# A change to a kernel

A Trainium2 kernel in raw Bass. Each change is traced through the code before it is run; then its result is given, and at the end why.

## The inputs

From the reference program:

~~~python
kernel_name = 'mk_conv_preact_d2_conv_nhwc64_81653b'
_drawn_inputs = setup_inputs
def setup_inputs(seed: int = 0):
    np.random.seed(seed)
    _w = jnp.asarray
    def _rec_inputs():
        import jax
        import jax.numpy as jnp
        _gk = jax.random.key(seed)
        x = -0.000125 + 0.9999 * jax.random.normal(jax.random.fold_in(_gk, 1), (8, 256, 256, 64), jnp.float32)
        return x
    x = _rec_inputs()
    def _L0_conv_setup():
        import jax, jax.numpy as jnp
        import numpy as np
        B, H, W, C = (8, 256, 256, 64)
        M1, M2 = (32, 32)
        SCALE = 1.0 / (C * C)
        def _compl_mul2d(inp, weights):
            return jnp.einsum('bxyi,ioxy->bxyo', inp, weights)
        key = jax.random.key(seed)
        ku, k1, k2, k3, k4 = jax.random.split(key, 5)
        u = jax.random.normal(ku, (B, H, W, C), dtype=jnp.float32)
        wshape = (C, C, M1, M2)
        w_pos_r = SCALE * jax.random.normal(k1, wshape, dtype=jnp.float32)
        w_pos_i = SCALE * jax.random.normal(k2, wshape, dtype=jnp.float32)
        w_neg_r = SCALE * jax.random.normal(k3, wshape, dtype=jnp.float32)
        w_neg_i = SCALE * jax.random.normal(k4, wshape, dtype=jnp.float32)
        return {'u': u, 'w_pos_r': w_pos_r, 'w_pos_i': w_pos_i, 'w_neg_r': w_neg_r, 'w_neg_i': w_neg_i}
    _L0_conv_all = _L0_conv_setup()
    _L0_conv_in = {k: v for k, v in _L0_conv_all.items() if k in ('w_pos_r', 'w_pos_i', 'w_neg_r', 'w_neg_i', )}
    del _L0_conv_all
    def _L1_conv_setup():
        import jax, jax.numpy as jnp
        import numpy as np
        from jax import lax
        N, H, W, C_IN = (16, 112, 112, 64)
        C_OUT, KSIZE, STRIDE, PAD = (64, 3, 1, 1)
        key = jax.random.key(seed)
        kx, kw = jax.random.split(key)
        x = jax.random.normal(kx, (N, H, W, C_IN), dtype=jnp.float32)
        fan_in = KSIZE * KSIZE * C_IN
        fan_out = KSIZE * KSIZE * C_OUT
        std = np.sqrt(2.0 / (fan_in + fan_out)).astype(np.float32)
        kernels = jax.random.normal(kw, (C_OUT, KSIZE, KSIZE, C_IN), dtype=jnp.float32) * std
        return {'x': x, 'kernels': kernels, 'mode': 0}
    _L1_conv_all = _L1_conv_setup()
    _L1_conv_in = {k: v for k, v in _L1_conv_all.items() if k in ('kernels', )}
    del _L1_conv_all
    return {
        "x": x,
        "L0_conv_w_pos_r": _L0_conv_in["w_pos_r"],
        "L0_conv_w_pos_i": _L0_conv_in["w_pos_i"],
        "L0_conv_w_neg_r": _L0_conv_in["w_neg_r"],
        "L0_conv_w_neg_i": _L0_conv_in["w_neg_i"],
        "L1_conv_kernels": _L1_conv_in["kernels"],
    }
def setup_inputs(seed=0):
    import zlib
    import numpy as np
    out = dict(_drawn_inputs(seed))
    spreads = {}
    factors = {'L0_conv_w_pos_r': 64.0,
     'L0_conv_w_pos_i': 64.0,
     'L0_conv_w_neg_r': 64.0,
     'L0_conv_w_neg_i': 64.0}
    for name, (base, spread) in spreads.items():
        noise = np.random.default_rng([zlib.crc32(name.encode()), seed]).standard_normal(out[name].shape)
        drawn = base * np.exp(spread * noise) if base else spread * noise
        out[name] = jnp.asarray(drawn.astype(out[name].dtype))
    for name, factor in factors.items():
        out[name] = (out[name] * factor).astype(out[name].dtype)
    return out
~~~

## The kernel

This version passes the check below. Parts that the changes do not touch are left out, as marked.

~~~python
import numpy as np
import concourse.bass as bass
from concourse import mybir
from contextlib import ExitStack
F32 = mybir.dt.float32
F32R = mybir.dt.float32r
F16 = mybir.dt.float16
ALU = mybir.AluOpType
ACT = mybir.ActivationFunctionType
AX = mybir.AxisListType
P = 128
B, H, W, C = 8, 256, 256, 64
NKX, NKY = 64, 32
NPIX = H * W
GRP = 2
NORM = float(GRP * NPIX)
EPS = 1e-5
RC = 16
CPI = H // RC
NCH = B * CPI
GIVEN = 1
KC = 4
MC = KC * NKY
WSCALE = 8192.0
CW = {}
# ... lines 26 to 30 left out
NCONST = _at
def constants():
    cst = np.zeros((P, NCONST), np.float64)
    def put(name, a):
        cst[:, CW[name][0]:CW[name][1]] = np.asarray(a).reshape(P, -1)
# ... lines 36 to 55 left out
    same = (k % C) // GRP == (m % C) // GRP
# ... lines 57 to 65 left out
    def __init__(self, eng, sem, before, steps):
        self.eng, self.sem, self.before, self.steps, self.n = eng, sem, before, steps, 0
    def __call__(self, ins):
        self.start(ins)
        self.settle()
    def start(self, ins):
        self.n += 1
        ins.then_inc(self.sem, 1)
    def settle(self):
        self.eng.wait_ge(self.sem, self.before + self.n)
    def end(self):
        assert self.n == self.steps, self.n
def program(nc, x, w_pos_r, w_pos_i, w_neg_r, w_neg_i, ker, cst_in, out):
    modes_x = nc.dram_tensor("modes_x", [B, P, NKX * NKY], F32, kind="Internal").ap()
    modes_o = nc.dram_tensor("modes_o", [2, B, NKX, NKY * C], F32, kind="Internal").ap()
    with ExitStack() as ctx:
        sb = lambda name, shape, dt=F32: ctx.enter_context(nc.sbuf_tensor(name, shape, dt))
        sem = lambda name: ctx.enter_context(nc.semaphore(name))
        ps = ctx.enter_context(nc.psum_tensor("ps", [P, 8, 512], F32))
        cst = sb("cst", [P, NCONST])
        con = lambda name: cst[:, CW[name][0]:CW[name][1]]
# ... lines 87 to 97 left out
        with ExitStack() as ctx_am:
            room = ctx_am.enter_context(nc.sbuf_tensor("room", [P, 2 * C * MC], F32))
            late = ctx_am.enter_context(nc.sbuf_tensor("late", [P, 2 * C * MC], F32))
            xs = ctx_am.enter_context(nc.sbuf_tensor("m_x", [P, 2, B, MC], F32))
            xc = ctx_am.enter_context(nc.sbuf_tensor("a_xc", [P, NKX, NKY], F32))
            w_first = [ctx_am.enter_context(nc.semaphore(f"w_in{u}")) for u in range(2)]
            xs_in = [ctx_am.enter_context(nc.semaphore(f"xs_in{u}")) for u in range(2)]
            xc_stored = ctx_am.enter_context(nc.semaphore("xc_stored"))
# ... lines 106 to 108 left out
def setup(nc, cst_in, ker, ps, cst, con, ones, halves, taps, w_sq, fi_hi, fi_lo):
    with ExitStack() as ctx:
        kw = ctx.enter_context(nc.sbuf_tensor("kw", [C, 9, 2, C], F32))
        w_part = ctx.enter_context(nc.sbuf_tensor("w_part", [P, 1], F32))
        w_junk = ctx.enter_context(nc.sbuf_tensor("w_junk", [P, 3 * 4 * C], F32))
        raw = ctx.enter_context(nc.sbuf_tensor("raw_taps", [P, 3, 4 * C], F32))
        sem = lambda name: ctx.enter_context(nc.semaphore(name))
# ... lines 116 to 119 left out
        def _(sync):
            sync.dma_start(cst[:, :], cst_in).then_inc(consts_in, 16)
            for r in range(2):
                sync.dma_start(kw[:, :, r, :], ker.rearrange("o y x i -> o (y x) i")).then_inc(kernels_in, 16)
        @block.tensor
        def _(pe):
            pe.wait_ge(consts_in, 16)
            pe.wait_ge(kernels_in, 32)
            ident64 = con("ident")[0:C, 0:C]
            for tap in range(9):
                last = nc.tensor.transpose(ps[:, tap // 8, (tap % 8) * C:(tap % 8 + 1) * C],
                                           kw[:, tap, :, :].rearrange("o r i -> o (r i)"), ident64)
            last.then_inc(turned, 1)
            pe.wait_ge(squared, 1)
            pe.wait_ge(filled, 2)
            nc.tensor.matmul(ps[:, 2, 0:1], halves[:, :], w_part[:, :], start=True, stop=True).then_inc(summed, 1)
        @block.vector
        def _(dve):
# ... lines 138 to 156 left out
            dve.wait_ge(squared, 2)
            nc.vector.tensor_tensor(raw[:, 0, :], raw[:, 0, :], raw[:, 2, :], ALU.add).then_inc(filled, 1)
            dve.wait_ge(filled, 5)
            nc.vector.tensor_scalar(raw[:, 0, :], raw[:, 0, :], 0.5, None, ALU.mult).then_inc(filled, 1)
# ... lines 161 to 163 left out
            dve.wait_ge(consts_in, 16)
            nc.vector.tensor_copy(fi_hi[:, :], con("fi")).then_inc(split, 1)
            dve.wait_ge(split, 1)
            nc.vector.tensor_tensor(fi_lo[:, :], con("fi"), fi_hi[:, :].bitcast(F32), ALU.subtract)
            dve.wait_ge(summed, 1)
            nc.vector.tensor_copy(w_sq[:, :], ps[:, 2, 0:1])
def weight_pairs(w_pair):
    return [w.rearrange("i o (m k) y -> m i o (k y)", k=2 * KC) for w in w_pair]
def phase_a(nc, x, w_pos, modes_x, ps, con, con_in, ident, ones, mean0, dev0, room, late, xs, xc, w_first, xs_in, xc_stored):
    NX = 8
    CB = 4
    CG = 16
    KB = 8
    NTR, NHG, NKB = C // CB, C // CG, NKY // KB
    FIRST = 2
    POOL_ADDS = (4, 6, 9, 11, 14)
    DVE_SUMS = tuple(n for n in range(CPI) if n != FIRST and n not in POOL_ADDS)
    NDS, NPA = len(DVE_SUMS), len(POOL_ADDS)
    HDFT_AT = (1, 3, 6, 9)
    TURN_AT = (10, 11, 12, 13)
    SUMS_AT = 15
    RED_AT = 1
    x_v = x.rearrange("b (n r) (p j) c -> (b n) p r (j c)", r=RC, j=2)
    with ExitStack() as ctx:
        sb = lambda name, shape, dt=F32: ctx.enter_context(nc.sbuf_tensor(name, shape, dt))
        sem = lambda name: ctx.enter_context(nc.semaphore(name))
# ... lines 190 to 212 left out
        STATS = 6
        fw = con("fw").rearrange("p (j k) -> p j k", j=2)
        fh = con("fh").rearrange("p (g f k) -> p g f k", g=2, f=2)
        def late_free(eng):
            eng.wait_ge(turned, B * NTR + GIVEN)
            eng.wait_ge(sq_summed, B * NDS + GIVEN)
            eng.wait_ge(acc_summed, B + GIVEN)
        @block.sync
        def _(sync):
            def load(n, u):
                for half in (slice(0, RC // 2), slice(RC // 2, RC)):
                    sync.dma_start(xt[:, u, half, :], x_v[n][:, half]).then_inc(x_in[u], 16)
            for u in range(NX):
                load(u, u)
# ... lines 227 to 239 left out
        def _(pe):
            def over_h(b, q):
                pe.wait_ge(gh_even, b * (NTR // 2) + NTR // 2)
                pe.wait_ge(gh_odd, b * (NTR // 2) + NTR // 2)
                pe.wait_ge(xh_evac, b * NHG + (q + 1))
                pe.wait_ge(xc_ready, b + GIVEN)
                for n, (g, f) in enumerate(((0, 0), (0, 1), (1, 0), (1, 1))):
                    lo = 64 * g + 32 * f
                    last = nc.tensor.matmul(ps[:, 6 + q % 2, :], fh[:, g, f, :],
                                            gh[:, CG * q:CG * (q + 1), lo:lo + NKY], start=(n == 0), stop=(n == 3))
                last.then_inc(hdft_done, 1)
            def turn_modes(b, q, shared):
                if shared and q >= 2:
                    pe.wait_ge(xc_half, q - 1)
                pe.wait_ge(xh_evac, b * NHG + (NHG + 2))
                pe.wait_ge(xc_evac, b * NKB + (q + 1))
                for i in range(KB // 2):
                    ky = KB * q + 2 * i
                    last = nc.tensor.transpose(ps[:, 2 + q % 2, i * P:(i + 1) * P],
                                               xh[:, ky:ky + 2, :].rearrange("p y c -> p (y c)"), ident)
                last.then_inc(mode_turned, 1)
            def sums(b, shared):
                if shared:
                    pe.wait_ge(xc_half, NKB)
                pe.wait_ge(xc_evac, b * NKB + (NKB + 2))
                pe.wait_ge(red_ready, b + 1 + GIVEN)
                nc.tensor.matmul(ps[:, 6, 0:1], red4[:, :, :, :].rearrange("p a g e -> p (a g e)"),
                                 ones[:, 0:1], start=True, stop=True)
                nc.tensor.matmul(ps[:, 6, 1:2], con("pair_re"), xc[:, 0, 0:1],
                                 start=True, stop=True).then_inc(sums_done, 1)
            def rest(b, n, shared=False):
                if n in HDFT_AT:
                    over_h(b, HDFT_AT.index(n))
                if n in TURN_AT:
                    turn_modes(b, TURN_AT.index(n), shared)
                if n == SUMS_AT:
                    sums(b, shared)
# ... lines 277 to 302 left out
            def take_modes(b, q, parities=(0, 1)):
                if q == 0:
                    act.wait_ge(xc_stored, b * 16 + 16)
                act.wait_ge(mode_turned, b * NKB + (q + 1) + GIVEN)
                bank = ps[:, 2 + q % 2, :].rearrange("p (y f k) -> p f k y", y=KB // 2, f=2)
                for f in range(2):
                    for e in parities:
                        last = nc.scalar.activation(xc[C * f:C * f + C, :, KB * q + e:KB * (q + 1):2],
                                                    bank[C * e:C * e + C, f, :, :], ACT.Copy)
                last.then_inc(xc_evac, 1)
# ... lines 313 to 348 left out
        def _(dve):
            def sum_chunk(b, n):
                if n in DVE_SUMS:
                    k = DVE_SUMS.index(n)
                    dve.wait_ge(sq_done, b * CPI + (n + 1))
                    if k == 0:
                        dve.wait_ge(totalled, b + GIVEN)
                    nc.vector.tensor_reduce(red[:, k, :], sq[:, k % 2, :].rearrange("p (m g e) -> p g m e", g=C // GRP, e=GRP),
                                            AX.XY, ALU.add).then_inc(sq_summed, 1)
            def sum_acc(b):
                dve.wait_ge(sq_pool_added, b * NPA + NPA + GIVEN)
                nc.vector.tensor_reduce(red[:, NDS, :], acc[:, :].rearrange("p (m g e) -> p g m e", g=C // GRP, e=GRP),
                                        AX.XY, ALU.add).then_inc(acc_summed, 1)
            def group(b):
                dve.wait_ge(acc_summed, b + 1 + GIVEN)
                dve.wait_ge(sq_summed, b * NDS + NDS + GIVEN)
                dve.wait_ge(sums_done, b + GIVEN)
                nc.vector.tensor_reduce(tot[:, :], red[:, :, :].rearrange("p n g -> p g n"), AX.X, ALU.add).then_inc(totalled, 1)
                dve.wait_ge(totalled, b + 1 + GIVEN)
                for a in range(2):
                    last = nc.vector.tensor_copy(red4[:, a, :, :], tot[:, :].unsqueeze(2).broadcast_to([P, C // GRP, GRP]))
                last.then_inc(red_ready, 1)
            def take_h(b, q):
                if q == 0:
                    dve.wait_ge(mode_turned, b * NKB + GIVEN)
                dve.wait_ge(hdft_done, b * NHG + (q + 1) + GIVEN)
                nc.vector.tensor_copy(xh[:, :, CG * q:CG * (q + 1)],
                                      ps[:, 6 + q % 2, :].rearrange("p (c y) -> p y c", c=CG)).then_inc(xh_evac, 1)
            def take_odd_modes(b, q):
                if q == 0:
                    dve.wait_ge(xc_stored, b * 16 + 16)
                dve.wait_ge(mode_turned, b * NKB + (q + 1) + GIVEN)
                bank = ps[:, 2 + q % 2, :].rearrange("p (y f k) -> p f k y", y=KB // 2, f=2)
                for f in range(2):
                    last = nc.vector.tensor_copy(xc[C * f:C * f + C, :, KB * q + 1:KB * (q + 1):2], bank[C:P, f, :, :])
                last.then_inc(xc_half, 1)
# ... lines 385 to 395 left out
            def rest(b, n):
                if n == RED_AT:
                    sum_acc(b)
                    group(b)
                if n - 1 in HDFT_AT:
                    take_h(b, HDFT_AT.index(n - 1))
# ... lines 402 to 432 left out
        @block.gpsimd
        def _(pool):
            def adds(b):
                for k, n in enumerate(POOL_ADDS):
                    pool.wait_ge(sq_done, b * CPI + (n + 1))
                    pool.wait_ge(sq_pool_added, b * NPA + k + GIVEN)
                    nc.gpsimd.tensor_tensor(acc[:, :], acc[:, :], sq[:, 2, :], ALU.add).then_inc(sq_pool_added, 1)
            def store(b):
                pool.wait_ge(xc_ready, b + 1 + GIVEN)
                pool.dma_start(modes_x[b], xc[:, :, :].rearrange("p k y -> p (k y)")).then_inc(xc_stored, 16)
            pool.dma_start(seed[:, :], con_in).then_inc(xc_stored, 16)
            adds(0)
            with pool.Fori(1, B) as b:
                adds(b)
                store(b - 1)
            pool.wait_ge(xc_stored, B * 16)
            for u in range(2):
                pool.dma_start(xs[:, u, 0:B - 1, :], xs_v[u][:, 0:B - 1, :]).then_inc(xs_in[u], 16)
            store(B - 1)
def phase_m(nc, w_pos, w_neg, modes_x, modes_o, ps, con, con_in, dev0, room, late, xs, xc, w_first, xs_in, xc_stored):
    NM = NKX // KC
    NW = 4
    TQ = 4
    KT = NKY // TQ
    with ExitStack() as ctx:
        sb = lambda name, shape, dt=F32: ctx.enter_context(nc.sbuf_tensor(name, shape, dt))
        sem = lambda name: ctx.enter_context(nc.semaphore(name))
# ... lines 460 to 473 left out
        NJ = NM // 2
        HALF = NJ // 2
        def part_of(j, ri):
            return wt[j % 2][C * ri:C * ri + C, :, :], w_v[j // HALF][ri][j % HALF]
        @block.sync
        def _(sync):
            for j in range(2, NJ):
                sync.wait_ge(o_done, (2 * j - 3) * KC + (2 * KC + GIVEN))
                sync.dma_start(*part_of(j, 0)).then_inc(w_in[j % 2], 16)
# ... lines 483 to 513 left out
            step(nc.vector.tensor_scalar(rstd[:, 1, :], rstd[:, 0, :], con("sgn"), None, ALU.mult))
# ... lines 515 to 532 left out
        def _(act):
            act.wait_ge(var_ready, 1)
            nc.scalar.activation(rstd[:, 4, :], rstd[:, 3, :], ACT.Sqrt).then_inc(sqrt_done, 1)
            for n in range(NM):
                u = n % 2
                act.wait_ge(o_stored[u], n // 2 * 64 + 16)
                for k in range(KC):
                    act.wait_ge(o_done, KC * n + (k + 1 + KC) + GIVEN)
                    nc.scalar.activation(ot[:, u, k, :], ps[:, KC * u + k, :], ACT.Copy).then_inc(o_evac, 1)
                if u == 1 and n // 2 + 2 < NJ:
                    act.dma_start(*part_of(n // 2 + 2, 1)).then_inc(w_in[n // 2 % 2], 16)
        @block.gpsimd
        def _(pool):
            def load_x(n):
                pool.dma_start(xs[:, n % 2, 0:B - 1, :], xs_v[n][:, 0:B - 1, :]).then_inc(xs_in[n % 2], 16)
            def store(n):
                u = n % 2
                pool.wait_ge(o_evac, KC * n + (KC + 8))
                for tq in range(TQ):
                    pool.dma_start(o_v[n, tq], ot[32 * tq:32 * tq + 2 * B, u, :, :]).then_inc(o_stored[u], 16)
            for u in range(2):
                pool.dma_start(seed[:, u, :], con_in).then_inc(o_stored[u], 16)
            nc.gpsimd.memset(st[:, :, :, 2 * B:], 0.0).then_inc(st_cleared, 1)
            for n in range(NM):
                if n + 2 < NM:
                    pool.wait_ge(xs_read, n + 1)
                    load_x(n + 2)
                store(n)
            for u in range(2):
                pool.wait_ge(o_stored[u], NM // 2 * 64 + 16)
            pool.wait_ge(xc_stored, B * 16 + 16)
def phase_b(nc, x, out, modes_x, modes_o, ps, con, con_in, ident, ones, halves, taps, w_sq, mean0, dev0, fi_hi, fi_lo):
    RB = 8
    NB = H // RB
    NBLK = B * NB
    OB = 2
    NY = H // 4
    NG = B * NY
    NXC = H // RC
    XU = 3
    RING = 16
    ZW = W + 2
    PH = P
    PARTS = (2, 3, 0, 1)
    NP = len(PARTS)
    NV = NP - 1
    NOT = NKY // 8
    NHB = 8
    NTB = 2 * NHB
    CT = C // (2 * NHB)
    HH = H // 2
    NF = 3
    Y0, S0, CV = 0, 2, 4
    x_v = x.rearrange("b (n r) (p j) c -> b n p j r c", r=RC, j=2)
    out_v = out.rearrange("b (n r) (p j) c -> b n p r (j c)", r=RB, j=2)
    with ExitStack() as ctx:
        sb = lambda name, shape, dt=F32: ctx.enter_context(nc.sbuf_tensor(name, shape, dt))
        sem = lambda name: ctx.enter_context(nc.semaphore(name))
        om = [sb(f"b_om{i}", [P, NKY, C]) for i in range(2)]
        xm = sb("b_xm", [P, NKX, NKY])
        oc = sb("b_oc", [P, NKX, NKY])
        th = sb("b_th", [P, H, C], F32R)
        xt = sb("b_xt", [P, XU, 2, RC, C])
        ob = sb("b_ob", [P, OB, RB, 2 * C])
        vb = sb("b_vb", [P, 4, 2, NP, PH])
        zh = sb("b_zh", [P, RING, NP, PH], F16)
        zl = sb("b_zl", [P, RING, NP, PH], F16)
        wh = [sb(f"b_wh{i}", [P, NP, 4, C], F16) for i in range(2)]
        wl = [sb(f"b_wl{i}", [P, NP, 4, C], F16) for i in range(2)]
        m1 = sb("b_m1", [P, RB * C])
        wc = sb("b_wc", [P, 2, C])
        diag = sb("b_diag", [P, C])
        mrow = [sb(f"b_mrow{i}", [P, C]) for i in range(2)]
        yb = sb("b_yb", [P, 2, 2, ZW])
        sc = sb("b_sc", [P, 56])
        seed = sb("b_seed", [1, OB, 8])
        col = {n: sc[:, i:i + 1] for i, n in enumerate(
            ("part", "dc", "mean", "mean_d", "var", "sd", "sigma", "w1", "w2", "fro", "froot", "f", "sigma_f",
             "rstd0", "rstd1", "inv_f0", "inv_f1", "neg_inv_f0", "neg_inv_f1"))}
        of = lambda name, bn: col[f"{name}{bn % 2}"]
        terms = sb("b_terms", [P, 2, 11])
        eh = con("eh").rearrange("p (f h) -> p f h", f=2)
        om_in, xm_in = sem("om_in"), sem("xm_in")
        x_in = [sem(f"bx_in{u}") for u in range(XU)]
        oc_turned, oc_evac, oc_first = sem("oc_turned"), sem("oc_evac"), sem("oc_first")
        squares_done, part_ready, group_done, var_ready, sd_ready = map(sem, ("squares_done", "part_ready", "group_done", "b_var_ready", "sd_ready"))
        sig_done, fro_ready, froot_ready = map(sem, ("sig_done", "fro_ready", "froot_ready"))
        mean_ready, mrow_done, om_fixed, next_ready = map(sem, ("mean_ready", "mrow_done", "om_fixed", "next_ready"))
        f_ready, next_wh_ready, wc_made = sem("f_ready"), sem("next_wh_ready"), sem("wc_made")
        t_done, t_hi, t_lo = map(sem, ("t_done", "t_hi", "t_lo"))
        y_done, y_evac, v_sum, v_diff = map(sem, ("y_done", "y_evac", "v_sum", "v_diff"))
        m1_evac, m1_ready = sem("m1_evac"), sem("m1_ready")
        z_hi, z_lo, conv_done, out_evac = map(sem, ("z_hi", "z_lo", "conv_done", "out_evac"))
        out_stored = [sem(f"out_stored{u}") for u in range(OB)]
        bstep, cleared = sem("bstep"), sem("cleared")
        block = ctx.enter_context(nc.Block())
        YG = 8
        YE = 2
        SLOT = 4
        CG = NP + 1
        STEPS = 30
        banks_at = lambda k: [g for g in (2 * k + NF, 2 * k + NF + 1) if g < NG]
        TB0 = 6
        t_slot = lambda bn, hf, q: q % TB0 if bn == 0 and hf == 0 else q % 2
        LOAD_XM, LOAD_OM, TURN = (0, 5), (2, 3), (8, 9, 10, 11)
        GROUP, NORMS, ROOT_SD, ROOT_FRO, HIGH_W = 15, 18, 18, 20, 29
        PIECES_AT = (9, 10, 11, 12, 13, 14, 16, 17, 19, 28, 29, 30, 31)
        T_LATER = 20
        def t_bank_at(k):
            b, kb = divmod(k, NB)
            if kb < NHB:
                return b, 1, kb
            if T_LATER <= kb < T_LATER + NHB and b + 1 < B:
                return b + 1, 0, kb - T_LATER
            return None
        def next_image_at(k, whens):
            b, kb = divmod(k, NB)
            return whens.index(kb) if b + 1 < B and kb in whens else None
        @block.sync
        def _(sync):
            def load_x(m):
                for j in range(2):
                    sync.dma_start(xt[:, m % XU, j, :, :], x_v[m // NXC, m % NXC][:, j]).then_inc(x_in[m % XU], 16)
            for u in range(OB):
                sync.dma_start(seed[:, u, :], con_in).then_inc(out_stored[u], 16)
            sync.wait_ge(om_in, 32)
            for m in range(XU):
                load_x(m)
            for k in range(NBLK):
                if k % 2 == 0 and k // 2 + XU < B * NXC:
                    sync.wait_ge(y_done, 2 * k + 4 + YG)
                    load_x(k // 2 + XU)
                sync.wait_ge(out_evac, NV * (k + 1) + NV)
                sync.dma_start(out_v[k // NB, k % NB], ob[:, k % OB, :, :]).then_inc(out_stored[k % OB], 16)
            for u in range(OB):
                sync.wait_ge(out_stored[u], NBLK // OB * 16 + 16)
        @block.tensor
        def _(pe):
            def turn_modes(bn, q):
                if q == 0:
                    pe.wait_ge(om_in, bn * 32 + 32)
                    pe.wait_ge(t_lo, bn * NTB + GIVEN)
                if q >= 2:
                    pe.wait_ge(squares_done, bn * NOT + (q - 1))
                for i in range(4):
                    ky = 8 * q + 2 * i
                    last = nc.tensor.transpose(ps[:, S0 + q % 2, i * P:(i + 1) * P],
                                               om[bn % 2][:, ky:ky + 2, :].rearrange("p y c -> p (y c)"), ident)
                last.then_inc(oc_turned, 1)
            def group_sums(bn):
                pe.wait_ge(part_ready, bn + 1 + GIVEN)
                pe.wait_ge(squares_done, bn * NOT + NOT)
                nc.tensor.matmul(ps[:, S0, 0:1], con("pair_all"), col["part"], start=True, stop=True)
                nc.tensor.matmul(ps[:, S0, 1:2], con("pair_re"), col["dc"], start=True, stop=True).then_inc(group_done, 1)
            def norm_sums(bn):
                pe.wait_ge(var_ready, bn + 1)
                nc.tensor.matmul(ps[:, S0, 2:3], halves[:, :], col["var"], start=True, stop=True).then_inc(sig_done, 1)
                pe.wait_ge(mean_ready, bn + 1)
                nc.tensor.matmul(ps[:, S0 + 1, 0:C], ones[:, :], diag[:, :], start=True, stop=True).then_inc(mrow_done, 1)
            def t_bank(bn, hf, q):
                if hf == 0 and q == 0:
                    pe.wait_ge(om_fixed, bn + 1)
                    pe.wait_ge(fro_ready, bn + 1)
                first = bn == 0 and hf == 0
                if first and q >= TB0:
                    pe.wait_ge(t_lo, q - TB0 + 1 + GIVEN)
                if not first and (hf == 1 or q >= 2):
                    pe.wait_ge(t_lo, bn * NTB + (hf * NHB + q - 1) + GIVEN)
                for i in range(CT):
                    for half in range(2):
                        c = CT * q + i + half * (C // 2)
                        for f in range(2):
                            lo = 64 * half + 32 * f
                            last = nc.tensor.matmul(ps[lo:lo + NKY, S0 + t_slot(bn, hf, q), i * HH:(i + 1) * HH],
                                                    om[bn % 2][:, :, c], eh[:, f, hf * HH:(hf + 1) * HH],
                                                    start=True, stop=True)
                last.then_inc(t_done, 1)
            def y_pixels(g):
                m = g // 4
                if g % 4 == 0:
                    pe.wait_ge(x_in[m % XU], m // XU * 32 + 32)
                pe.wait_ge(y_evac, g + 1)
                pe.wait_ge(v_sum, g - 1 + SLOT)
                bank = Y0 + g % 2
                for k in range(2):
                    r = (g % 4) * 4 + 2 * k
                    for jj in range(2):
                        j = 1 - jj
                        nc.tensor.matmul(ps[:, bank, k * W + jj * P:k * W + (jj + 1) * P],
                                         xt[:, m % XU, j, r:r + 2, :].rearrange("p r c -> p (r c)"), ident, is_transpose=True,
                                         start=(k == 0 and jj == 0), stop=False, skip_group_check=True)
            def y_waves(g):
                b, n = divmod(g, NY)
                if n % (NY // 2) == 0:
                    pe.wait_ge(t_lo, b * NTB + (NHB + n // (NY // 2) * NHB) + GIVEN)
                bank = Y0 + g % 2
                for k in range(2):
                    r = 4 * n + 2 * k
                    for f in (fi_hi, fi_lo):
                        last = nc.tensor.matmul(ps[:, bank, k * W:(k + 1) * W],
                                                th[:, r:r + 2, :].rearrange("p r c -> p (r c)"), f[:, :],
                                                start=False, stop=(f is fi_lo and k == 1), skip_group_check=True)
                last.then_inc(y_done, 1)
            def product(k, i):
                b, kb = divmod(k, NB)
                first_block, last_block = kb == 0, kb == NB - 1
                if i == 0:
                    pe.wait_ge(z_lo, 2 * k + (2 if last_block else 3) + SLOT)
                    if first_block:
                        pe.wait_ge(next_ready, b + 1)
# ... lines 743 to 769 left out
            for k in range(NBLK):
                b = k // NB
                for g in banks_at(k):
                    y_pixels(g)
                for g in banks_at(k):
                    y_waves(g)
                late = k % NB == T_LATER
                if t_bank_at(k) and not late:
                    t_bank(*t_bank_at(k))
                for i in range(NP):
                    product(k, i)
                    if i == 1:
                        turn = next_image_at(k, TURN)
                        if turn is not None:
                            turn_modes(b + 1, turn)
                        if next_image_at(k, (GROUP,)) is not None:
                            group_sums(b + 1)
                        if next_image_at(k, (NORMS,)) is not None:
                            norm_sums(b + 1)
                        if t_bank_at(k) and late:
                            t_bank(*t_bank_at(k))
        def z_slot(t, g):
            return t[:, (2 * g) % RING:(2 * g) % RING + 2, :, :].rearrange("p k v e -> p (k v e)")
        def v_slot(g):
            return vb[:, g % 4, :, :, :].rearrange("p k v e -> p (k v e)")
        @block.scalar
        def _(act):
            def load_om(bn, ri):
                if bn >= 2:
                    act.wait_ge(t_done, (bn - 1) * NTB + GIVEN)
                act.dma_start(om[bn % 2][NKX * ri:NKX * ri + NKX, :, :].rearrange("p y o -> p (y o)"),
                              modes_o[ri, bn]).then_inc(om_in, 16)
            def load_xm(bn, piece):
                act.wait_ge(part_ready, bn + GIVEN)
                rows = slice(NKX // 2 * piece, NKX // 2 * (piece + 1))
                act.dma_start(xm[:, rows, :].rearrange("p k y -> p (k y)"),
                              modes_x[bn].rearrange("p (k y) -> p k y", y=NKY)[:, rows, :].rearrange("p k y -> p (k y)")).then_inc(xm_in, 16)
            def take_modes(bn, q):
                if q == 0:
                    act.wait_ge(part_ready, bn + GIVEN)
                act.wait_ge(oc_turned, bn * NOT + (q + 1))
                bank = ps[:, S0 + q % 2, :].rearrange("p (y f k) -> p f k y", y=4, f=2)
                for f in range(2):
                    last = nc.scalar.activation(oc[C * f:C * f + C, :, 8 * q:8 * q + 8:2], bank[0:C, f, :, :], ACT.Copy)
                if bn > 0:
                    for f in range(2):
                        last = nc.scalar.activation(oc[C * f:C * f + C, :, 8 * q + 1:8 * q + 8:2], bank[C:P, f, :, :], ACT.Copy)
                last.then_inc(oc_evac, 1)
                act.wait_ge(oc_evac, bn * NOT + (q + 1))
                if bn == 0:
                    act.wait_ge(oc_first, q + 1)
                acc = terms[:, bn % 2, q:q + 1]
                if q == 0:
                    rest = ps[0:C, S0, P:]
                    nc.scalar.activation(rest, rest, ACT.Square, accum_out=acc[0:C])
                    low, acc = ps[C:P, S0, :], acc[C:P]
                else:
                    low = ps[:, S0 + q % 2, :]
                nc.scalar.activation(low, low, ACT.Square, accum_out=acc).then_inc(squares_done, 1)
            def root_sd(bn):
                act.wait_ge(var_ready, bn + 1)
                nc.scalar.activation(col["sd"], col["var"], ACT.Sqrt).then_inc(sd_ready, 1)
            def root_fro(bn):
                act.wait_ge(fro_ready, bn + 1)
                nc.scalar.activation(col["froot"], col["fro"], ACT.Sqrt).then_inc(froot_ready, 1)
            def high_weights(bn):
                act.wait_ge(f_ready, bn + 1)
                nc.scalar.activation(wh[bn % 2][:, :, :, :], taps[:, :, :, :], ACT.Copy, scale=col["f"]).then_inc(next_wh_ready, 1)
                if bn > 0:
                    act.wait_ge(next_ready, bn)
                for r in range(2):
                    half = slice(C * r, C * r + C)
                    last = nc.scalar.activation(wc[half, :, :], taps[half, 2:4, 1 + r, :], ACT.Copy, scale=col["f"][half])
                last.then_inc(wc_made, 1)
            def t_high(bn, hf, q):
                if q == 0 and bn > 0:
                    act.wait_ge(y_done, (bn - 1) * NY + (hf + 1) * (NY // 2) + YG)
                act.wait_ge(t_done, bn * NTB + (hf * NHB + q + 1) + GIVEN)
                for half in range(2):
                    c = CT * q + half * (C // 2)
                    last = nc.scalar.activation(
                        th[64 * half:64 * half + 64, hf * HH:(hf + 1) * HH, c:c + CT],
                        ps[64 * half:64 * half + 64, S0 + t_slot(bn, hf, q), :].rearrange("p (c h) -> p h c", c=CT),
                        ACT.Copy)
                last.then_inc(t_hi, 1)
            def take_y(g):
                act.wait_ge(y_done, g + 1 + YG)
                act.wait_ge(v_diff, g - 1 + SLOT)
                nc.scalar.activation(yb[:, g % 2, :, 1:1 + W], ps[:, Y0 + g % 2, :].rearrange("p (k w) -> p k w", k=2),
                                     ACT.Copy).then_inc(y_evac, 1)
            def high(g, k):
                for s in (v_sum, v_diff):
                    act.wait_ge(s, g + 1 + SLOT)
                if k > 0:
                    act.wait_ge(conv_done, (k - 1) * NP + CG)
                if g % NY == 0:
                    act.wait_ge(f_ready, g // NY + 1)
                nc.scalar.activation(z_slot(zh, g), v_slot(g), ACT.Copy, scale=of("rstd", g // NY)).then_inc(z_hi, 1)
            def take_m1(k):
                act.wait_ge(conv_done, NP * k + 1 + CG)
                act.wait_ge(out_evac, NV * k + 1)
                nc.scalar.activation(m1[:, :], ps[:, CV, :], ACT.Copy, scale=of("inv_f", k // NB)).then_inc(m1_evac, 1)
            for ri in range(2):
                load_om(0, ri)
            for piece in range(2):
                load_xm(0, piece)
            for q in range(NOT):
                take_modes(0, q)
            root_sd(0)
            root_fro(0)
            for q in range(NHB):
                t_high(0, 0, q)
            high_weights(0)
            act.wait_ge(cleared, 1)
            take_y(0)
            for g in range(NF):
                if g + 1 < NF:
                    take_y(g + 1)
                high(g, 0)
            for k in range(NBLK):
                b = k // NB
                for g in banks_at(k):
                    take_y(g)
                take_m1(k)
                for g in banks_at(k):
                    high(g, k)
                if t_bank_at(k):
                    t_high(*t_bank_at(k))
                piece = next_image_at(k, LOAD_XM)
                if piece is not None:
                    load_xm(b + 1, piece)
                ri = next_image_at(k, LOAD_OM)
                if ri is not None:
                    load_om(b + 1, ri)
                turn = next_image_at(k, TURN)
                if turn is not None:
                    take_modes(b + 1, turn)
                if next_image_at(k, (ROOT_SD,)) is not None:
                    root_sd(b + 1)
                if next_image_at(k, (ROOT_FRO,)) is not None:
                    root_fro(b + 1)
                if next_image_at(k, (HIGH_W,)) is not None:
                    high_weights(b + 1)
        @block.vector
        def _(dve):
            v = nc.vector
            def take_first_modes(q):
                dve.wait_ge(oc_turned, q + 1)
                bank = ps[:, S0 + q % 2, :].rearrange("p (y f k) -> p f k y", y=4, f=2)
                for f in range(2):
                    last = v.tensor_copy(oc[C * f:C * f + C, :, 8 * q + 1:8 * q + 8:2], bank[C:P, f, :, :])
                last.then_inc(oc_first, 1)
                dve.wait_ge(oc_first, q + 1)
            def cross(q):
                def piece(bn, step):
                    acc = terms[:, bn % 2, 4 + q:5 + q]
                    ky = slice(8 * q + (q == 0), 8 * q + 8)
                    dve.wait_ge(oc_evac, bn * NOT + (q + 1))
                    if q == 0:
                        dve.wait_ge(xm_in, bn * 32 + 32)
                    step.start(v.scalar_tensor_tensor(xm[:, :, ky], xm[:, :, ky], 1.0, oc[:, :, ky], ALU.mult, ALU.mult, accum_out=acc))
                return piece
            def column0(bn, step):
                acc = terms[:, bn % 2, :]
                step.settle()
                step.start(v.tensor_tensor(col["dc"], oc[:, 0, 0:1], xm[:, 0, 0:1], ALU.add))
                step.start(v.tensor_tensor(acc[:, 10:11], oc[:, 0, 0:1], oc[:, 0, 0:1], ALU.mult))
                step.start(v.scalar_tensor_tensor(xm[:, 1:32, 1], oc[:, 1:32, 0], 2.0, oc[:, 63:32:-1, 0],
                                                  ALU.mult, ALU.mult, accum_out=acc[:, 9:10]))
                step.settle()
                step.start(v.scalar_tensor_tensor(xm[:, :, 0], xm[:, :, 0], 4.0, oc[:, :, 0], ALU.mult, ALU.add))
            def whole_part(bn, step):
                acc = terms[:, bn % 2, :]
                step.settle()
                step(v.scalar_tensor_tensor(xm[:, :, 0], xm[:, :, 0], 1.0, oc[:, :, 0], ALU.mult, ALU.mult, accum_out=acc[:, 8:9]))
                dve.wait_ge(squares_done, bn * NOT + NOT)
                step(v.scalar_tensor_tensor(xm[:, 0, 0:11], acc[:, :], 1.0, con("part_weights"), ALU.mult, ALU.mult,
                                            accum_out=col["part"]))
                v.memset(sc[:, 47:48], 0.0).then_inc(part_ready, 1)
            def moments(bn, step):
                dve.wait_ge(group_done, bn + 1)
                step.start(v.tensor_scalar(col["mean_d"], ps[:, S0, 1:2], 1.0 / NORM, None, ALU.mult))
                step.start(v.scalar_tensor_tensor(col["w1"], ps[:, S0, 0:1], 1.0 / NPIX, dev0[:, bn:bn + 1], ALU.mult, ALU.add))
                step.settle()
                step.start(v.tensor_tensor(col["mean"], col["mean_d"], mean0[:, bn:bn + 1], ALU.add))
                step.start(v.scalar_tensor_tensor(col["w2"], ps[:, S0, 1:2], 1.0 / NORM, col["mean_d"], ALU.mult, ALU.mult))
            def variance(bn, step):
                step.settle()
                step.start(v.scalar_tensor_tensor(col["w1"], col["w1"], 1.0 / NORM, col["w2"], ALU.mult, ALU.subtract))
                v.tensor_scalar(diag[:, :], con("diag_top"), col["mean"], None, ALU.mult).then_inc(mean_ready, 1)
                step.settle()
                v.tensor_scalar(col["var"], col["w1"], 0.0, EPS, ALU.max, ALU.add).then_inc(var_ready, 1)
            def fix_modes(bn, step):
                mean_row = mrow[bn % 2]
                dve.wait_ge(mrow_done, bn + 1)
                step.settle()
                step.start(v.tensor_copy(mean_row[:, :], ps[:, S0 + 1, 0:C]))
                step.settle()
                v.scalar_tensor_tensor(om[bn % 2][0:1, 0, :], mean_row[0:1, :], float(-NPIX), om[bn % 2][0:1, 0, :],
                                       ALU.mult, ALU.add).then_inc(om_fixed, 1)
                dve.wait_ge(sig_done, bn + 1)
                v.tensor_tensor(col["fro"], ps[:, S0, 2:3], w_sq[:, :], ALU.add).then_inc(fro_ready, 1)
            def scales(bn, step):
                dve.wait_ge(sd_ready, bn + 1)
                dve.wait_ge(froot_ready, bn + 1)
                step.start(v.reciprocal(col["w1"], col["sd"]))
                step.start(v.reciprocal(col["w2"], col["froot"]))
                step.settle()
                step.start(v.tensor_tensor(col["w1"], col["w1"], col["var"], ALU.mult))
                step.start(v.tensor_scalar(col["f"], col["w2"], WSCALE, None, ALU.mult))
                step.settle()
                step.start(v.tensor_tensor(col["w1"], col["w1"], col["sd"], ALU.add))
            def scales_rest(bn, step):
                step.settle()
                step.start(v.tensor_scalar(col["sigma"], col["w1"], 0.5, None, ALU.mult))
                step.start(v.reciprocal(of("inv_f", bn), col["f"]))
                step.settle()
                step.start(v.reciprocal(of("rstd", bn), col["sigma"]))
                step.start(v.tensor_scalar(of("neg_inv_f", bn), of("inv_f", bn), -1.0, None, ALU.mult))
                step.start(v.scalar_tensor_tensor(col["sigma_f"], col["sigma"], 0.5, col["f"], ALU.mult, ALU.mult))
                step.settle()
                v.memset(sc[:, 47:48], 0.0).then_inc(f_ready, 1)
            def weights(bn, step):
                flat = lambda t: t[:, :, :, :].rearrange("p a q o -> p (a q o)")
                dve.wait_ge(next_wh_ready, bn + 1)
                step.start(v.scalar_tensor_tensor(flat(wl[bn % 2]), flat(taps), col["f"], flat(wh[bn % 2]), ALU.mult, ALU.subtract))
                dve.wait_ge(wc_made, bn + 1)
                wide = con("diag2").unsqueeze(1).broadcast_to([P, 2, C])
                step.start(v.scalar_tensor_tensor(wc[:, :, :], wide, col["sigma_f"], wc[:, :, :], ALU.mult, ALU.add))
            def centre(bn, step):
                step.settle()
# ... lines 1001 to 1009 left out
                v.memset(sc[:, 47:48], 0.0).then_inc(next_ready, 1)
            def t_low(bn, hf, q):
                dve.wait_ge(t_hi, bn * NTB + (hf * NHB + q + 1))
                rows = slice(hf * HH, (hf + 1) * HH)
                for half in range(2):
                    c = CT * q + half * (C // 2)
                    mine, other = slice(64 * half, 64 * half + 64), slice(64 * (1 - half), 64 * (1 - half) + 64)
                    last = v.tensor_tensor(th[other, rows, c:c + CT],
                                           ps[mine, S0 + t_slot(bn, hf, q), :].rearrange("p (c h) -> p h c", c=CT),
                                           th[mine, rows, c:c + CT].bitcast(F32), ALU.subtract)
                last.then_inc(t_lo, 1)
            def sums(g):
                dve.wait_ge(y_evac, g + 1 + YE)
                dve.wait_ge(z_lo, g + 1)
                even = yb[:, g % 2, :, 1 + PH:1 + W]
                odd = ps[:, Y0 + g % 2, :].rearrange("p (k w) -> p k w", k=2)[:, :, 0:PH]
                v.tensor_tensor(vb[:, g % 4, :, 2, :], even, odd, ALU.add)
                v.tensor_tensor(vb[:, g % 4, :, 3, :], even, odd, ALU.subtract).then_inc(v_sum, 1)
            def low(g):
                dve.wait_ge(z_hi, g + 1)
                v.scalar_tensor_tensor(z_slot(zl, g), v_slot(g), of("rstd", g // NY), z_slot(zh, g),
                                       ALU.mult, ALU.subtract).then_inc(z_lo, 1)
            def take(k, i):
# ... lines 1033 to 1037 left out
                if i == 1:
                    dve.wait_ge(out_stored[k % OB], k // OB * 16 + 16)
                    dve.wait_ge(m1_ready, k + 1)
                    v.scalar_tensor_tensor(even, bank, inv_f, start, ALU.mult, ALU.add)
                    v.scalar_tensor_tensor(odd, bank, neg_inv_f, start, ALU.mult, ALU.add).then_inc(out_evac, 1)
                else:
                    dve.wait_ge(out_evac, k * NV + NV + 1)
                    side, scale = ((even, inv_f), (odd, neg_inv_f))[i - 2]
                    v.scalar_tensor_tensor(side, bank, scale, side, ALU.mult, ALU.add).then_inc(out_evac, 1)
            pieces = (cross(0), cross(1), cross(2), cross(3), column0, whole_part, moments, variance, fix_modes,
                      scales, scales_rest, weights, centre)
# ... lines 1049 to 1070 left out
            for k in range(NBLK):
# ... lines 1072 to 1081 left out
                for g in new[1:]:
                    sums(g)
                piece = next_image_at(k, PIECES_AT)
                if piece is not None:
                    pieces[piece](b + 1, step)
                for g in new:
                    low(g)
# ... lines 1089 to 1091 left out
            for i in (2, 3):
                take(NBLK - 1, i)
        @block.gpsimd
        def _(pool):
            def diffs(g):
                pool.wait_ge(y_evac, g + 1 + YE)
                pool.wait_ge(z_lo, g + 1)
                cols = yb[:, g % 2, :, :].rearrange("p k (g e) -> p k g e", g=2)
                nc.gpsimd.tensor_tensor(vb[:, g % 4, :, 0:2, :], cols[:, :, :, 0:PH], cols[:, :, :, 1:1 + PH], ALU.subtract)\
                    .then_inc(v_diff, 1)
            def add_mean(k):
                pool.wait_ge(m1_evac, k + 1 + GIVEN)
                if k % NB == 0:
                    pool.wait_ge(next_ready, k // NB + 1)
                rows = m1[:, :].rearrange("p (r o) -> p r o", o=C)
                nc.gpsimd.tensor_tensor(rows, rows, mrow[k // NB % 2][:, :].unsqueeze(1).broadcast_to([P, RB, C]), ALU.add)\
                    .then_inc(m1_ready, 1)
            for g in range(NF):
                diffs(g)
            for k in range(NBLK):
                for g in banks_at(k):
                    diffs(g)
                add_mean(k)
_INS = ["x", "L0_conv_w_pos_r", "L0_conv_w_pos_i", "L0_conv_w_neg_r", "L0_conv_w_neg_i", "L1_conv_kernels"]
def kernel(**inputs):
    import concourse.bacc as bacc
    from concourse.bass_utils import run_bass_kernel_spmd
    nc = bacc.Bacc("TRN2", target_bir_lowering=False, num_devices=1)
    arrays, args = {}, []
    for name in _INS:
        arrays[name] = np.ascontiguousarray(inputs[name])
    arrays["constants"] = constants()
    for name, a in arrays.items():
        args.append(nc.dram_tensor(name, a.shape, mybir.dt.from_np(a.dtype), kind="ExternalInput").ap())
    out = nc.dram_tensor("out", (B, H, W, C), F32, kind="ExternalOutput").ap()
    program(nc, *args, out)
    r = run_bass_kernel_spmd(nc, [arrays], core_ids=[0])
    return r.results[0]["out"]
~~~

## The check

Each version is built for the chip and then run in the instruction-level simulator with its race detector on. The run must end, and the outputs must be finite and agree with the reference within bounds. A version can fail by a data race, a semaphore race, a deadlock, NaN or inf, wrong values, a read of memory that it has not written, or a refusal by the build. The simulator fills memory that was never written with NaN and refuses most reads of bytes that still belong to an earlier tile. The race detector takes semaphore waits and drains, with what follows from them, as order. Queue order serves between TensorE's matmuls and transposes, except in the row-tile case below; on another engine it does not order a compute instruction's write after an earlier compute instruction's read, whatever the distance. It also counts as data races, when nothing orders them, two engines on one PSUM bank and 32-partition quadrant, reads included; two matmuls from different row tiles of one tiling mode into one bank and quadrant; and two Pool instructions in which different Q7 cores both read or both write the same 16 partitions, the cores being counted from each operand's start partition. A wait on an engine's compute instruction covers its earlier compute instructions. Most reads of SBUF or PSUM bytes last written under another tensor's name are refused, padding included.

## Change 1, to the kernel above

~~~diff
--- before.py
+++ after.py
@@ -569,7 +569,7 @@
     NY = H // 4
     NG = B * NY
     NXC = H // RC
-    XU = 3
+    XU = 2
     RING = 16
     ZW = W + 2
     PH = P
@@ -588,7 +588,8 @@
     with ExitStack() as ctx:
         sb = lambda name, shape, dt=F32: ctx.enter_context(nc.sbuf_tensor(name, shape, dt))
         sem = lambda name: ctx.enter_context(nc.semaphore(name))
-        om = [sb(f"b_om{i}", [P, NKY, C]) for i in range(2)]
+        omr = sb("b_om", [P, 3, NKY, C])
+        om, turned_om = [omr[:, 2 * i, :, :] for i in range(2)], omr[:, 1, :, :]
         xm = sb("b_xm", [P, NKX, NKY])
         oc = sb("b_oc", [P, NKX, NKY])
         th = sb("b_th", [P, H, C], F32R)
@@ -612,7 +613,7 @@
         of = lambda name, bn: col[f"{name}{bn % 2}"]
         terms = sb("b_terms", [P, 2, 11])
         eh = con("eh").rearrange("p (f h) -> p f h", f=2)
-        om_in, xm_in = sem("om_in"), sem("xm_in")
+        om_in, xm_in, omr_in, omr_ready = map(sem, ("om_in", "xm_in", "omr_in", "omr_ready"))
         x_in = [sem(f"bx_in{u}") for u in range(XU)]
         oc_turned, oc_evac, oc_first = sem("oc_turned"), sem("oc_evac"), sem("oc_first")
         squares_done, part_ready, group_done, var_ready, sd_ready = map(sem, ("squares_done", "part_ready", "group_done", "b_var_ready", "sd_ready"))
@@ -634,7 +635,7 @@
         banks_at = lambda k: [g for g in (2 * k + NF, 2 * k + NF + 1) if g < NG]
         TB0 = 6
         t_slot = lambda bn, hf, q: q % TB0 if bn == 0 and hf == 0 else q % 2
-        LOAD_XM, LOAD_OM, TURN = (0, 5), (2, 3), (8, 9, 10, 11)
+        LOAD_XM, LOAD_OM, TURN, LOAD_OMR, NEG_OMR = (0, 5), (2, 3), (8, 9, 10, 11), (12, 13), (15, 16, 17, 18)
         GROUP, NORMS, ROOT_SD, ROOT_FRO, HIGH_W = 15, 18, 18, 20, 29
         PIECES_AT = (9, 10, 11, 12, 13, 14, 16, 17, 19, 28, 29, 30, 31)
         T_LATER = 20
@@ -691,6 +692,7 @@
                 nc.tensor.matmul(ps[:, S0 + 1, 0:C], ones[:, :], diag[:, :], start=True, stop=True).then_inc(mrow_done, 1)
             def t_bank(bn, hf, q):
                 if hf == 0 and q == 0:
+                    pe.wait_ge(omr_ready, 4 * bn + 4)
                     pe.wait_ge(om_fixed, bn + 1)
                     pe.wait_ge(fro_ready, bn + 1)
                 first = bn == 0 and hf == 0
@@ -698,14 +700,14 @@
                     pe.wait_ge(t_lo, q - TB0 + 1 + GIVEN)
                 if not first and (hf == 1 or q >= 2):
                     pe.wait_ge(t_lo, bn * NTB + (hf * NHB + q - 1) + GIVEN)
+                odd = bn % 2
                 for i in range(CT):
                     for half in range(2):
                         c = CT * q + i + half * (C // 2)
-                        for f in range(2):
-                            lo = 64 * half + 32 * f
-                            last = nc.tensor.matmul(ps[lo:lo + NKY, S0 + t_slot(bn, hf, q), i * HH:(i + 1) * HH],
-                                                    om[bn % 2][:, :, c], eh[:, f, hf * HH:(hf + 1) * HH],
-                                                    start=True, stop=True)
+                        lo = 64 * half
+                        last = nc.tensor.matmul(ps[lo:lo + 2 * NKY, S0 + t_slot(bn, hf, q), i * HH:(i + 1) * HH],
+                                                omr[:, odd:odd + 2, :, c].rearrange("p f y -> p (f y)"),
+                                                eh[:, odd, hf * HH:(hf + 1) * HH], start=True, stop=True)
                 last.then_inc(t_done, 1)
             def y_pixels(g):
                 m = g // 4
@@ -799,6 +801,11 @@
                     act.wait_ge(t_done, (bn - 1) * NTB + GIVEN)
                 act.dma_start(om[bn % 2][NKX * ri:NKX * ri + NKX, :, :].rearrange("p y o -> p (y o)"),
                               modes_o[ri, bn]).then_inc(om_in, 16)
+            def load_omr(bn, ri):
+                if bn > 0:
+                    act.wait_ge(t_done, bn * NTB + GIVEN)
+                lo = NKX * (1 - ri)
+                act.dma_start(turned_om[lo:lo + NKX, :, :].rearrange("p y o -> p (y o)"), modes_o[ri, bn]).then_inc(omr_in, 16)
             def load_xm(bn, piece):
                 act.wait_ge(part_ready, bn + GIVEN)
                 rows = slice(NKX // 2 * piece, NKX // 2 * (piece + 1))
@@ -873,6 +880,8 @@
                 load_om(0, ri)
             for piece in range(2):
                 load_xm(0, piece)
+            for ri in range(2):
+                load_omr(0, ri)
             for q in range(NOT):
                 take_modes(0, q)
             root_sd(0)
@@ -901,6 +910,9 @@
                 ri = next_image_at(k, LOAD_OM)
                 if ri is not None:
                     load_om(b + 1, ri)
+                ri = next_image_at(k, LOAD_OMR)
+                if ri is not None:
+                    load_omr(b + 1, ri)
                 turn = next_image_at(k, TURN)
                 if turn is not None:
                     take_modes(b + 1, turn)
@@ -965,6 +977,10 @@
                 step.settle()
                 step.start(v.tensor_copy(mean_row[:, :], ps[:, S0 + 1, 0:C]))
                 step.settle()
+                if bn % 2:
+                    dve.wait_ge(omr_ready, 4 * bn + 4)
+                    v.scalar_tensor_tensor(turned_om[64:65, 0, :], mean_row[64:65, :], float(-NPIX), turned_om[64:65, 0, :],
+                                           ALU.mult, ALU.add)
                 v.scalar_tensor_tensor(om[bn % 2][0:1, 0, :], mean_row[0:1, :], float(-NPIX), om[bn % 2][0:1, 0, :],
                                        ALU.mult, ALU.add).then_inc(om_fixed, 1)
                 dve.wait_ge(sig_done, bn + 1)
@@ -1106,12 +1122,21 @@
                 rows = m1[:, :].rearrange("p (r o) -> p r o", o=C)
                 nc.gpsimd.tensor_tensor(rows, rows, mrow[k // NB % 2][:, :].unsqueeze(1).broadcast_to([P, RB, C]), ALU.add)\
                     .then_inc(m1_ready, 1)
+            def negate(bn, piece):
+                pool.wait_ge(omr_in, bn * 32 + 32)
+                some = turned_om[:, 8 * piece:8 * piece + 8, :].rearrange("p y o -> p (y o)")
+                nc.gpsimd.tensor_scalar(some, some, con("sgn"), -1.0 if bn % 2 else 1.0, ALU.mult, ALU.mult).then_inc(omr_ready, 1)
+            for piece in range(4):
+                negate(0, piece)
             for g in range(NF):
                 diffs(g)
             for k in range(NBLK):
                 for g in banks_at(k):
                     diffs(g)
                 add_mean(k)
+                piece = next_image_at(k, NEG_OMR)
+                if piece is not None:
+                    negate(k // NB + 1, piece)
 _INS = ["x", "L0_conv_w_pos_r", "L0_conv_w_pos_i", "L0_conv_w_neg_r", "L0_conv_w_neg_i", "L1_conv_kernels"]
 def kernel(**inputs):
     import concourse.bacc as bacc
~~~

### Trace

1. Hunks in order.
- `XU` 3→2: `b_xt` slots and `x_in` count.
- `b_om0`/`b_om1` become one `omr` [P, 3, NKY, C]: `om` is slots 0 and 2, `turned_om` slot 1.
- New semaphores `omr_in` and `omr_ready`.
- New schedule tuples `LOAD_OMR` = (12, 13) and `NEG_OMR` = (15..18).
- `t_bank`: one wait added; two M=32 matmuls replaced by one M=64 matmul with moving `eh[:, odd]`.
- Act: `load_omr`, its prologue calls and its loop calls.
- DVE `fix_modes`: for odd images, a wait and a write of `turned_om[64:65, 0, :]`.
- Pool: `negate`, four prologue calls, and loop calls after `add_mean`.

2. Space. `b_om` was 2 × 32·64·4 = 16384 B and is now 24576 B. One `b_xt` slot is 2·16·64·4 = 8192 B and leaves. The net is 0 B. Semaphores change by +2 for the new pair and −1 for `bx_in2`, so one more is alive.

3. Does the two-slot x ring overwrite live rows? Sync at even k waits for `y_done` ≥ 2k+4+YG, then loads m = k//2+2 into slot (k//2)%2. The former occupant m' = k//2 feeds groups 2k..2k+3, and `y_done` = g+1+YG marks group g, so the wait covers group 2k+3. At k=0, m=2 goes to slot 0 after groups 0..3. At k=126, m=65 goes to slot 1 after groups 252..255. At k=252 (B·NXC = 128, NBLK = 256), k//2+2 = 128 and no load is made. The constant 2k+4 did not depend on XU=3, because the reused slot is always that of m = k//2.

4. Can that ring starve PE? At block k PE does groups 2k+3 and 2k+4. Group 8 (m=2) is reached at k=2, while its load was issued in sync iteration 0 before the `out_evac` wait of block 0. At general even k, m = k//2+2 starts at group 2k+8, needed at block k+2. Sync needs only group 2k+3 of block k. The `x_in` wait `m // XU * 32 + 32` gives 32 for m=0,1 and 64 for m=2,3, two DMAs of 16 each. The next increments on a slot follow `y_done`, hence follow PE's own wait, so no count is met by the wrong DMA.

5. The new matmul's operands. `omr[:, odd:odd + 2, :, c]` has f step 2048 and y step 64, and 32·64 = 2048, so `(f y)` merges into one step of 64 with 64 columns. K is 128. The output `ps[lo:lo + 64, ...]` starts at 0 or 64 with 128 columns at i·128, i<4, inside one bank. Start partitions are quadrant-aligned, and both halves use the full row span, so no two row tiles meet. Each group is a single `start=True, stop=True`, so cleared bits cost nothing. Rows lo..lo+31 and lo+32..lo+63 cover exactly what f=0 and f=1 wrote before.

6. Values for an even image. Columns 0..31 are om, columns 32..63 are turned, and the moving operand is `eh[:, 0]`. For an inverse transform with real modes above imaginary ones, eh0 = (cos; −sin) and eh1 = (sin; cos). `load_omr` puts ri=0 at partitions 64.. and ri=1 at 0... Scaling by sgn·1.0 with sgn = (+; −) gives (oi; −or), whose product with eh0 is oi·cos + or·sin, equal to the old f=1 rows. The definitions of `eh` and `sgn` are left out (constants), so their signs are not closed by a printed line.

7. Odd image. Columns 0..31 are turned and 32..63 are om[1] (slot 2), with moving `eh[:, 1]`. om·eh1 is the old f=1. Scaling by −sgn gives (−oi; or), whose product with eh1 is −oi·sin + or·cos, the old f=0. Both parities agree under one convention.

8. Does the mean correction reach every copy it must? In an even image the real row uses the corrected om partition 0. Turned partition 64 holds an uncorrected −or, but it meets −sin(0) = 0 at kx=0. In an odd image the real row comes from turned partition 64 with cos(0) = 1, and `turned_om[64:65, 0, :]` receives −NPIX·mean there, the sign being + after negation. `mean_row[64:65]` was written by `tensor_copy(mean_row[:, :], ...)` over all partitions, and `step.settle()` precedes. Both tensor inputs start at partition 64, one quadrant, so the Trainium skill's VectorE hang rule about inputs in different quadrants is not triggered.

9. Order around slot 1, write side. The DMA increments `omr_in` by 16 for each of two halves, and Pool waits for bn·32+32: 32, 64, ..., 256 for bn=7. Each image adds 32, so the full count covers both DMAs. The DMAs for bn+1 follow `t_done`, which follows PE's `omr_ready` wait, which follows Pool's wait. Pool's four pieces give `omr_ready` 4·bn+4. The DVE fix waits for the same value, then `om_fixed` on the following DVE instruction covers it. PE waits for both.

10. Overwrite side. `load_omr(bn)` waits for `t_done` ≥ bn·NTB+GIVEN, meaning all 16 banks of every earlier image. For bn=1 that is 17, reached by image 0's last half-1 bank in block 7; the load stands at block 12. Pool and DVE writes precede PE's reads through `omr_ready` and `om_fixed`, so they too are ordered. `load_om(b+1)` at blocks 2 and 3 writes only the other om slot (0 or 2) while PE reads slot b's pair, with no shared bytes.

11. Deadlock at startup? Act issues `load_omr(0, ·)` before `take_modes`, with no wait at bn=0. Pool negates four pieces, then starts `diffs`. PE's first `t_bank` needs `omr_ready` 4, and nothing in Pool's path before it depends on PE. It closes.

12. Deadlock in steady state? Pool negates at kb 15..18 after `add_mean`, with loads at 12 and 13. DVE `fix_modes` is piece 8, at kb=19, and for odd images waits for Pool's kb=18. Pool there needs `m1_evac` of block 18, hence act `take_m1(18)`, hence PE's first conv product of block 18 and `out_evac` 3·18+1. None of the printed waits looks at DVE iteration 19; `norm_sums` in block 18 needs `variance` from iteration 17. PE's late `t_bank` at kb=20 needs both. Parts of `product`, `take` and the DVE loop are left out.

13. Pool operand legality: `turned_om` flattened to [P, 512] in SBUF from partition 0, in place, scalar pointer `con("sgn")` plus an immediate, no PSUM. Each core keeps its own 16 partitions, and the pieces are disjoint. All bytes of slot 1 are written by two 64-partition DMAs under the name `b_om` before the first read.

14. Weighing. No race, count error or cycle was found. The riskiest access is DVE's odd-image write to `turned_om[64:65]`, closed by `dve.wait_ge(omr_ready, 4 * bn + 4)` ahead and `om_fixed` behind. The remaining doubt is the sign convention in the left-out constants, whose failure would be wrong values. The forecast is a pass.

Verdict before the run: it passes the check (chance of passing: 83 in 100).

### Result

The version passed the check. It also gave the right result on a Trainium2 chip.

## Why change 1 passed

A near version failed with a data race:

~~~text
RaceCondition: Serialization hazard (Pool instruction with Q7 core 4 reading SBUF partitions 64-79 then Pool instruction with Q7 core 0 reading SBUF partitions 64-79): the earlier instruction is Pool instruction #293 and engine Pool is only synchronized with Pool instructions through #290 when the current instruction issues; two Q7 cores both reading, or both writing, the same 16 SBUF partitions at the same time can corrupt data and hang the Pool engine (seen on trn2 hardware). Make the Pool engine wait for the earlier instruction's completion before it issues the current one.
Earlier instruction:
[cut]
~~~

From that version to this one:

~~~diff
--- before.py
+++ after.py
@@ -1125,7 +1125,6 @@
             def negate(bn, piece):
                 pool.wait_ge(omr_in, bn * 32 + 32)
-                half = slice(0, NKX) if bn % 2 else slice(NKX, 2 * NKX)
-                some = turned_om[half, 8 * piece:8 * piece + 8, :].rearrange("p y o -> p (y o)")
-                nc.gpsimd.tensor_scalar(some, some, -1.0, None, ALU.mult).then_inc(omr_ready, 1)
+                some = turned_om[:, 8 * piece:8 * piece + 8, :].rearrange("p y o -> p (y o)")
+                nc.gpsimd.tensor_scalar(some, some, con("sgn"), -1.0 if bn % 2 else 1.0, ALU.mult, ALU.mult).then_inc(omr_ready, 1)
             for piece in range(4):
                 negate(0, piece)
~~~

The riskiest place is the Pool queue, where `negate` now stands directly behind `add_mean` and `diffs`. By the check, a Pool instruction counts its Q7 cores from its operand's start partition, and two different cores that both read or both write the same 16 partitions need an ordering wait.

Here `some = turned_om[:, 8 * piece:8 * piece + 8, :]` starts at partition 0, as do `vb[:, g % 4, :, 0:2, :]`, the `yb` columns, `m1` and `mrow`. Core 4 therefore has partitions 64-79 in every one of them, and no extra wait is needed. The sign moves into `con("sgn")` times `-1.0 if bn % 2 else 1.0`.

The near version used `half`, which for an even image starts at partition 64, so its core 0 reads 64-79. The message names core 4 on those partitions in the earlier instruction, Pool #293, with Pool ordered only through #290. An operand that gives 64-79 to core 4 starts at 0. The pair is likely `add_mean` followed by `negate` for image 2; the cut message does not name them. For image 2, `pool.wait_ge(omr_in, bn * 32 + 32)` covers DMAs issued at blocks 12 and 13 of the image before, so it does not order the `add_mean` that stands just ahead of `negate` at block 15 or later.

The other new accesses are closed by `omr_in`, `omr_ready`, `om_fixed` and the `t_done` wait in `load_omr`.

The trace in hindsight. The forecast was right. Step 13 comes nearest to the deciding point: it sets the operand "from partition 0" and says each core keeps its own 16 partitions. It never compares that start with the neighbours `diffs` and `add_mean`, so the hazard shown by the near version was closed without being asked about. Steps 6 and 7 rested on the left-out definitions of `eh` and `sgn`; the correct values settle that sign convention. Step 12 rested partly on left-out parts of `product`, `take` and the DVE loop; the finished run settles its deadlock doubt.

To carry over. When a compute instruction is added to the Pool queue, compare the start partition of each operand with those of the Pool instructions before and after it, not of the nearest alone, and where they differ look for a wait on a Pool completion or a drain between them.
